# Setup block: the Pool engine's table-product loop over chunks and the semaphore that publishes its results to the other engines

A Trainium2 kernel in raw Bass, reviewed for correctness before it was run.

## The reference

~~~python
import numpy as np
import jax
import jax.numpy as jnp
def _softmax(x, axis=-1):
    return jax.nn.softmax(x, axis=axis)
def _gelu(x):
    return jax.nn.gelu(x, approximate=True)
def _silu(x):
    return jax.nn.silu(x)
def _sigmoid(x):
    return jax.nn.sigmoid(x)
def _layernorm(x, axis=-1, eps=1e-05):
    m = jnp.mean(x, axis=axis, keepdims=True)
    v = jnp.var(x, axis=axis, keepdims=True)
    return (x - m) / jnp.sqrt(v + eps)
def _scatter_add(tgt, idx, src, axis=0):
    return tgt.at[idx].add(src)
def _segment_sum(src, seg, n):
    return jax.ops.segment_sum(src, seg, n)
kernel_name = 'mk_vit_tower_cls_d1_tok_img4096_r4_efc593'
def setup_inputs(seed: int=0):
    np.random.seed(seed)
    _w = jnp.asarray
    def _rec_inputs():
        import jax
        import jax.numpy as jnp
        _rk = jax.random.key(seed)
        x = -0.00348982 + 0.707501 * jax.random.normal(jax.random.fold_in(_rk, 1), (64, 128, 64, 2), jnp.float32)
        cls_tok = 0.02 * jax.random.normal(jax.random.fold_in(_rk, 5), (1, 1, 1024), jnp.float32)
        return (x, cls_tok)
    x, cls_tok = _rec_inputs()
    def _L0_tok_setup():
        import jax, jax.numpy as jnp
        import numpy as np
        H, N, S, CH, LEN = (128, 64, 128, 1, 1024)
        def _s4d_kernel(log_dt, C, B, inv_A_real, A_imag, L):
            dt = jnp.exp(log_dt)
            Cc = C[..., 0] + 1j * C[..., 1]
            Bc = B[..., 0] + 1j * B[..., 1]
            A = -jnp.exp(inv_A_real) + 1j * A_imag
            rep = H // A.shape[0]
            A = jnp.tile(A, (rep, 1))
            Bc = jnp.tile(Bc, (rep, 1))
            dtA = A * dt[:, None]
            Cc = Bc[None, :, :] * Cc
            Cc = Cc * (jnp.exp(dtA) - 1.0) / A
            ell = jnp.arange(L, dtype=jnp.float32)
            V = jnp.exp(dtA[:, :, None] * ell)
            K = 2.0 * jnp.einsum('chn,hnl->chl', Cc, V).real
            return K.astype(jnp.float32)
        key = jax.random.key(seed)
        k1, k2 = jax.random.split(key, 2)
        log_dt = jax.random.uniform(k1, (H,), minval=float(np.log(0.001)), maxval=float(np.log(0.1))).astype(jnp.float32)
        inv_A_real = jnp.full((S, N), float(np.log(0.5)), dtype=jnp.float32)
        A_imag = jnp.tile((np.pi * jnp.arange(N, dtype=jnp.float32))[None, :], (S, 1))
        B = jnp.stack([jnp.ones((S, N), jnp.float32), jnp.zeros((S, N), jnp.float32)], axis=-1)
        C = (jax.random.normal(k2, (CH, H, N, 2)) * 0.5 ** 0.5).astype(jnp.float32)
        return {'log_dt': log_dt, 'C': C, 'B': B, 'inv_A_real': inv_A_real, 'A_imag': A_imag, 'L': LEN}
    _L0_tok_all = _L0_tok_setup()
    _L0_tok_in = {k: v for k, v in _L0_tok_all.items() if k in ('log_dt', 'B', 'inv_A_real', 'A_imag')}
    del _L0_tok_all
    def _L0_attn_setup():
        import jax, jax.numpy as jnp
        import numpy as np
        HID = 1024
        DM = 128
        DIN = 2 * DM
        DST = 16
        HD = 64
        NH = DIN // HD
        DCONV = 7
        CONV_DIM = DIN + 2 * DST
        DIN_PROJ = 2 * DIN + 2 * DST + 2 * NH
        SEQ, BATCH = (512, 4)
        def _causal_conv(x, w, b):
            y = jax.lax.conv_general_dilated(jnp.transpose(x, (0, 2, 1)), w, (1,), [(DCONV - 1, 0)], feature_group_count=CONV_DIM, dimension_numbers=('NCH', 'OIH', 'NCH'))
            return jnp.transpose(y, (0, 2, 1)) + b
        def _ssm_scan(x, dt, A, B, C):
            dA = jnp.exp(dt * A)
            dBx = dt[..., None] * x
            def step(h, t):
                dA_t, dBx_t, B_t, C_t = t
                h = dA_t[:, :, None, None] * h + dBx_t[..., None] * B_t[:, None, None, :]
                y = jnp.einsum('bhpn,bn->bhp', h, C_t)
                return (h, y)
            h0 = jnp.zeros((x.shape[0], NH, HD, DST), x.dtype)
            _, ys = jax.lax.scan(step, h0, (jnp.moveaxis(dA, 1, 0), jnp.moveaxis(dBx, 1, 0), jnp.moveaxis(B, 1, 0), jnp.moveaxis(C, 1, 0)))
            return jnp.moveaxis(ys, 0, 1)
        def _hydra(u, in_w, conv_w, conv_b, dt_bias, A_log, D, fcD_w, norm_w, out_w):
            b, l, _ = u.shape
            zxbcdt = u @ in_w.T
            z = zxbcdt[..., :DIN]
            xBC = zxbcdt[..., DIN:DIN + CONV_DIM]
            dt2 = zxbcdt[..., DIN + CONV_DIM:]
            dt_fw = jax.nn.softplus(dt2[..., :NH] + dt_bias)
            dt_bw = jax.nn.softplus(jnp.flip(dt2[..., NH:], 1) + dt_bias)
            xBC = jax.nn.silu(_causal_conv(xBC, conv_w, conv_b))
            xs = xBC[..., :DIN]
            Bm = xBC[..., DIN:DIN + DST]
            Cm = xBC[..., DIN + DST:]
            A = -jnp.exp(A_log)
            x4 = xs.reshape(b, l, NH, HD)
            y_fw = _ssm_scan(x4, dt_fw, A, Bm, Cm).reshape(b, l, DIN)
            y_bw = jnp.flip(_ssm_scan(jnp.flip(x4, 1), dt_bw, A, jnp.flip(Bm, 1), jnp.flip(Cm, 1)).reshape(b, l, DIN), 1)
            zero = jnp.zeros((b, 1, DIN), u.dtype)
            y = jnp.concatenate([zero, y_fw[:, :-1]], 1) + jnp.concatenate([y_bw[:, 1:], zero], 1)
            y = y + xs * jnp.repeat(xs @ fcD_w.T + D, HD, axis=-1)
            yz = y * jax.nn.silu(z)
            y = yz * jax.lax.rsqrt(jnp.mean(jnp.square(yz), -1, keepdims=True) + 1e-05) * norm_w
            return y @ out_w.T
        key = jax.random.key(seed)
        ks = jax.random.split(key, 12)
        rn = lambda k, shape, s=0.02: jax.random.normal(k, shape, jnp.float32) * s
        dt = jnp.exp(jax.random.uniform(ks[5], (NH,), jnp.float32, np.log(0.001), np.log(0.1)))
        return dict(x=jax.random.normal(ks[0], (SEQ, BATCH, HID), jnp.float32), w_down=rn(ks[1], (DM, HID)), b_down=jnp.zeros((DM,), jnp.float32), w_up=rn(ks[2], (HID, DM)), b_up=jnp.zeros((HID,), jnp.float32), gate1=jnp.asarray(0.6, jnp.float32), hy_in_w=rn(ks[3], (DIN_PROJ, DM)), hy_conv_w=rn(ks[4], (CONV_DIM, 1, DCONV), 0.2), hy_conv_b=jnp.zeros((CONV_DIM,), jnp.float32), hy_dt_bias=jnp.log(jnp.expm1(dt)), hy_A_log=jnp.log(jax.random.uniform(ks[6], (NH,), jnp.float32, 1.0, 16.0)), hy_D=jnp.ones((NH,), jnp.float32), hy_fcD_w=rn(ks[7], (NH, DIN)), hy_norm_w=jnp.ones((DIN,), jnp.float32), hy_out_w=rn(ks[8], (DM, DIN)))
    _L0_attn_all = _L0_attn_setup()
    _L0_attn_in = {k: v for k, v in _L0_attn_all.items() if k in ('w_down', 'b_down', 'w_up', 'b_up', 'gate1', 'hy_in_w', 'hy_conv_w', 'hy_conv_b', 'hy_dt_bias', 'hy_A_log', 'hy_D', 'hy_fcD_w', 'hy_norm_w', 'hy_out_w')}
    del _L0_attn_all
    def _L0_ffn_setup():
        import jax, jax.numpy as jnp
        import numpy as np
        SCALING = 32.0 / 16.0
        key = jax.random.key(seed)
        ks = jax.random.split(key, 7)
        B, T, D, O, R, E = (4, 512, 1024, 1024, 16, 8)
        x = jax.random.normal(ks[0], (B, T, D), dtype=jnp.float32)
        base_W = jax.random.normal(ks[1], (O, D), dtype=jnp.float32) * D ** (-0.5)
        base_b = jax.random.normal(ks[2], (O,), dtype=jnp.float32) * 0.01
        router_W = jax.random.normal(ks[3], (2 * E - 1, D), dtype=jnp.float32) * D ** (-0.5)
        router_b = jax.random.normal(ks[4], (2 * E - 1,), dtype=jnp.float32) * 0.01
        A = jax.random.normal(ks[5], (E, R, D), dtype=jnp.float32) * D ** (-0.5)
        Bm = jax.random.normal(ks[6], (E, O, R), dtype=jnp.float32) * R ** (-0.5)
        assigned_idx = 0
        others = [i for i in range(E) if i != assigned_idx]
        expert_map = jnp.array([assigned_idx] * E + others, dtype=jnp.int32)
        return {'x': x, 'base_W': base_W, 'base_b': base_b, 'router_W': router_W, 'router_b': router_b, 'A': A, 'B': Bm, 'expert_map': expert_map}
    _L0_ffn_all = _L0_ffn_setup()
    _L0_ffn_in = {k: v for k, v in _L0_ffn_all.items() if k in ('base_W', 'base_b', 'router_W', 'router_b', 'A', 'B', 'expert_map')}
    del _L0_ffn_all
    return {'x': x, 'cls_tok': cls_tok, 'L0_tok_log_dt': _L0_tok_in['log_dt'], 'L0_tok_B': _L0_tok_in['B'], 'L0_tok_inv_A_real': _L0_tok_in['inv_A_real'], 'L0_tok_A_imag': _L0_tok_in['A_imag'], 'L0_attn_w_down': _L0_attn_in['w_down'], 'L0_attn_b_down': _L0_attn_in['b_down'], 'L0_attn_w_up': _L0_attn_in['w_up'], 'L0_attn_b_up': _L0_attn_in['b_up'], 'L0_attn_gate1': _L0_attn_in['gate1'], 'L0_attn_hy_in_w': _L0_attn_in['hy_in_w'], 'L0_attn_hy_conv_w': _L0_attn_in['hy_conv_w'], 'L0_attn_hy_conv_b': _L0_attn_in['hy_conv_b'], 'L0_attn_hy_dt_bias': _L0_attn_in['hy_dt_bias'], 'L0_attn_hy_A_log': _L0_attn_in['hy_A_log'], 'L0_attn_hy_D': _L0_attn_in['hy_D'], 'L0_attn_hy_fcD_w': _L0_attn_in['hy_fcD_w'], 'L0_attn_hy_norm_w': _L0_attn_in['hy_norm_w'], 'L0_attn_hy_out_w': _L0_attn_in['hy_out_w'], 'L0_ffn_base_W': _L0_ffn_in['base_W'], 'L0_ffn_base_b': _L0_ffn_in['base_b'], 'L0_ffn_router_W': _L0_ffn_in['router_W'], 'L0_ffn_router_b': _L0_ffn_in['router_b'], 'L0_ffn_A': _L0_ffn_in['A'], 'L0_ffn_B': _L0_ffn_in['B'], 'L0_ffn_expert_map': _L0_ffn_in['expert_map']}
def reference(x, cls_tok, L0_tok_log_dt, L0_tok_B, L0_tok_inv_A_real, L0_tok_A_imag, L0_attn_w_down, L0_attn_b_down, L0_attn_w_up, L0_attn_b_up, L0_attn_gate1, L0_attn_hy_in_w, L0_attn_hy_conv_w, L0_attn_hy_conv_b, L0_attn_hy_dt_bias, L0_attn_hy_A_log, L0_attn_hy_D, L0_attn_hy_fcD_w, L0_attn_hy_norm_w, L0_attn_hy_out_w, L0_ffn_base_W, L0_ffn_base_b, L0_ffn_router_W, L0_ffn_router_b, L0_ffn_A, L0_ffn_B, L0_ffn_expert_map):
    import jax
    import jax.numpy as jnp
    def _L0_tok_ref(log_dt, C, B, inv_A_real, A_imag, L):
        import jax, jax.numpy as jnp
        import numpy as np
        H, N, S, CH, LEN = (128, 64, 128, 1, 1024)
        def _s4d_kernel(log_dt, C, B, inv_A_real, A_imag, L):
            dt = jnp.exp(log_dt)
            Cc = C[..., 0] + 1j * C[..., 1]
            Bc = B[..., 0] + 1j * B[..., 1]
            A = -jnp.exp(inv_A_real) + 1j * A_imag
            rep = H // A.shape[0]
            A = jnp.tile(A, (rep, 1))
            Bc = jnp.tile(Bc, (rep, 1))
            dtA = A * dt[:, None]
            Cc = Bc[None, :, :] * Cc
            Cc = Cc * (jnp.exp(dtA) - 1.0) / A
            ell = jnp.arange(L, dtype=jnp.float32)
            V = jnp.exp(dtA[:, :, None] * ell)
            K = 2.0 * jnp.einsum('chn,hnl->chl', Cc, V).real
            return K.astype(jnp.float32)
        return _s4d_kernel(log_dt, C, B, inv_A_real, A_imag, L)
    def _L0_attn_ref(x, w_down, b_down, w_up, b_up, gate1, hy_in_w, hy_conv_w, hy_conv_b, hy_dt_bias, hy_A_log, hy_D, hy_fcD_w, hy_norm_w, hy_out_w):
        import jax, jax.numpy as jnp
        import numpy as np
        HID = 1024
        DM = 128
        DIN = 2 * DM
        DST = 16
        HD = 64
        NH = DIN // HD
        DCONV = 7
        CONV_DIM = DIN + 2 * DST
        DIN_PROJ = 2 * DIN + 2 * DST + 2 * NH
        SEQ, BATCH = (512, 4)
        def _causal_conv(x, w, b):
            y = jax.lax.conv_general_dilated(jnp.transpose(x, (0, 2, 1)), w, (1,), [(DCONV - 1, 0)], feature_group_count=CONV_DIM, dimension_numbers=('NCH', 'OIH', 'NCH'))
            return jnp.transpose(y, (0, 2, 1)) + b
        def _ssm_scan(x, dt, A, B, C):
            dA = jnp.exp(dt * A)
            dBx = dt[..., None] * x
            def step(h, t):
                dA_t, dBx_t, B_t, C_t = t
                h = dA_t[:, :, None, None] * h + dBx_t[..., None] * B_t[:, None, None, :]
                y = jnp.einsum('bhpn,bn->bhp', h, C_t)
                return (h, y)
            h0 = jnp.zeros((x.shape[0], NH, HD, DST), x.dtype)
            _, ys = jax.lax.scan(step, h0, (jnp.moveaxis(dA, 1, 0), jnp.moveaxis(dBx, 1, 0), jnp.moveaxis(B, 1, 0), jnp.moveaxis(C, 1, 0)))
            return jnp.moveaxis(ys, 0, 1)
        def _hydra(u, in_w, conv_w, conv_b, dt_bias, A_log, D, fcD_w, norm_w, out_w):
            b, l, _ = u.shape
            zxbcdt = u @ in_w.T
            z = zxbcdt[..., :DIN]
            xBC = zxbcdt[..., DIN:DIN + CONV_DIM]
            dt2 = zxbcdt[..., DIN + CONV_DIM:]
            dt_fw = jax.nn.softplus(dt2[..., :NH] + dt_bias)
            dt_bw = jax.nn.softplus(jnp.flip(dt2[..., NH:], 1) + dt_bias)
            xBC = jax.nn.silu(_causal_conv(xBC, conv_w, conv_b))
            xs = xBC[..., :DIN]
            Bm = xBC[..., DIN:DIN + DST]
            Cm = xBC[..., DIN + DST:]
            A = -jnp.exp(A_log)
            x4 = xs.reshape(b, l, NH, HD)
            y_fw = _ssm_scan(x4, dt_fw, A, Bm, Cm).reshape(b, l, DIN)
            y_bw = jnp.flip(_ssm_scan(jnp.flip(x4, 1), dt_bw, A, jnp.flip(Bm, 1), jnp.flip(Cm, 1)).reshape(b, l, DIN), 1)
            zero = jnp.zeros((b, 1, DIN), u.dtype)
            y = jnp.concatenate([zero, y_fw[:, :-1]], 1) + jnp.concatenate([y_bw[:, 1:], zero], 1)
            y = y + xs * jnp.repeat(xs @ fcD_w.T + D, HD, axis=-1)
            yz = y * jax.nn.silu(z)
            y = yz * jax.lax.rsqrt(jnp.mean(jnp.square(yz), -1, keepdims=True) + 1e-05) * norm_w
            return y @ out_w.T
        x_init = x
        h = x @ w_down.T + b_down
        h = jnp.transpose(h, (1, 0, 2))
        h = jax.nn.gelu(h, approximate=False)
        xmid = h
        hp = (hy_in_w, hy_conv_w, hy_conv_b, hy_dt_bias, hy_A_log, hy_D, hy_fcD_w, hy_norm_w, hy_out_w)
        h = _hydra(h, *hp)
        h = _hydra(h, *hp)
        alpha = jax.nn.sigmoid(gate1)
        h = alpha * xmid + (1.0 - alpha) * h
        h = xmid + h
        h = h @ w_up.T + b_up
        return x_init + jnp.transpose(h, (1, 0, 2))
    def _L0_ffn_ref(x, base_W, base_b, router_W, router_b, A, B, expert_map):
        import jax, jax.numpy as jnp
        import numpy as np
        SCALING = 32.0 / 16.0
        E = A.shape[0]
        base_out = jnp.einsum('btd,od->bto', x, base_W) + base_b
        logits = jnp.einsum('btd,nd->btn', x, router_W) + router_b
        probs = jax.nn.softmax(logits, axis=-1)
        topk_p, topk_i = jax.lax.top_k(probs, E)
        mapped = expert_map[topk_i]
        onehot = (mapped[..., None] == jnp.arange(E)).astype(x.dtype)
        w = jnp.einsum('btk,btke->bte', topk_p, onehot)
        h = jnp.einsum('btd,erd->bter', x, A)
        lora = jnp.einsum('bter,eor->bto', h * w[..., None], B) * SCALING
        return base_out + lora
    h = _L0_tok_ref(L0_tok_log_dt, x, L0_tok_B, L0_tok_inv_A_real, L0_tok_A_imag, 1024)
    h = jnp.concatenate([jnp.broadcast_to(cls_tok, (h.shape[0], 1, h.shape[2])), h], axis=1)
    h = h + _L0_attn_ref(_layernorm(h, axis=-1), L0_attn_w_down, L0_attn_b_down, L0_attn_w_up, L0_attn_b_up, L0_attn_gate1, L0_attn_hy_in_w, L0_attn_hy_conv_w, L0_attn_hy_conv_b, L0_attn_hy_dt_bias, L0_attn_hy_A_log, L0_attn_hy_D, L0_attn_hy_fcD_w, L0_attn_hy_norm_w, L0_attn_hy_out_w)
    h = h + _L0_ffn_ref(_layernorm(h, axis=-1), L0_ffn_base_W, L0_ffn_base_b, L0_ffn_router_W, L0_ffn_router_b, L0_ffn_A, L0_ffn_B, L0_ffn_expert_map)
    return h
_drawn_inputs = setup_inputs
def setup_inputs(seed=0):
    import zlib
    import numpy as np
    out = dict(_drawn_inputs(seed))
    spreads = {'L0_tok_inv_A_real': (-0.6931471824645996, 0.2),
     'L0_attn_b_down': (0.0, 0.285),
     'L0_attn_b_up': (0.0, 0.1),
     'L0_attn_hy_conv_b': (0.0, 0.669),
     'L0_attn_hy_D': (1.0, 0.6),
     'L0_attn_hy_norm_w': (1.0, 0.6)}
    factors = {'L0_attn_hy_in_w': 4.988,
     'L0_attn_hy_conv_w': 8.0,
     'L0_attn_hy_dt_bias': 8.0,
     'L0_attn_hy_A_log': 8.0,
     'L0_attn_hy_fcD_w': 8.0,
     'L0_attn_hy_out_w': 5.183,
     'L0_ffn_base_b': 8.0,
     'L0_ffn_router_b': 7.275}
    for name, (base, spread) in spreads.items():
        noise = np.random.default_rng([zlib.crc32(name.encode()), seed]).standard_normal(out[name].shape)
        drawn = base * np.exp(spread * noise) if base else spread * noise
        out[name] = jnp.asarray(drawn.astype(out[name].dtype))
    for name, factor in factors.items():
        out[name] = (out[name] * factor).astype(out[name].dtype)
    return out
~~~

## The kernel before

This version failed with a data race:

~~~text
RaceCondition: Single-core race (core 0)
WRITE(dup) without proper synchronization with prior op READ(dup) which is Pool instruction #55, but this WRITE is only synchronized with Pool instructions through #54.
Prior Instruction I-176 :  PL TensorTensor wait:S[s_chain]>=4 out=[dt.float32@tab_set:[[2240, 128], [70, 16], [1, 16]]] in=[dt.float32@tab_set:[[2240, 128], [70, 16], [1, 16]], dt.float32@dup_set:[[512, 128], [1, 256]]] op=AluOpType.add 
Current Instruction I-180 :  PL TensorTensor out=[dt.float32@dup_set:[[512, 128], [1, 256]]] in=[dt.float32@Mt_set+256:[[512, 128], [1, 256]], dt.float32@v_be_set+16:[[128, 128], [1, 16], [0, 16]]] op=AluOpType.mult 
~~~

Parts that the change does not touch are left out, as marked.

~~~python
from contextlib import ExitStack
import numpy as np
import concourse.bass as bass
from concourse import mybir
F32 = mybir.dt.float32
F32R = mybir.dt.float32r
I32 = mybir.dt.int32
ALU = mybir.AluOpType
ACT = mybir.ActivationFunctionType
AX = mybir.AxisListType
P = 128
PI = float(np.pi)
EPS = 1e-5
ROUND = float(1.5 * 2 ** 23)
TURN = 6.283185
LOG1P = tuple(2.0 * c for c in (1.0000000039603822, 0.3333315734222377, 0.20012455115301675, 0.1398030151610831,
                                0.14089167577571976))
class Step:
    def __init__(self, sem, per, unit=1):
        self.sem, self.per, self.unit = sem, per, unit
    def after(self, eng, n, j=None):
        if isinstance(n, int) and n < 0:
# ... lines 23 to 25 left out
def build(nc, x, cls_tok, log_dt, tok_B, inv_A_real, A_imag, w_down, b_down, w_up, b_up, gate1, in_w,
          conv_w, conv_b, dt_bias, A_log, hy_D, fcD_w, norm_w, out_w, base_W, base_b, router_W, router_b,
          lora_A, lora_B, expert_map, out, pairs=64):
    CS, NHT, NST, _ = x.shape
    DM, HID = w_down.shape
    KC = HID // P
    DIN = out_w.shape[1]
    NH = A_log.shape[0]
    HD = DIN // NH
    DST = (conv_w.shape[0] - DIN) // 2
    TAPS = conv_w.shape[2]
    NE, RK, _ = lora_A.shape
    NR = router_W.shape[0]
    FW = HID + P + NR + 1
    HALF = HID // 2
    BCP = 48
    BIAS_ROWS, BIAS_LO = 64, 32
    TILES = pairs + 1
    CLS = pairs
    with ExitStack() as keep:
        def sb(name, shape, dt=F32, ctx=None):
            return (ctx or keep).enter_context(nc.sbuf_tensor(name, shape, dt))
        def sem(name):
            return keep.enter_context(nc.semaphore(name))
# ... lines 50 to 82 left out
        TP, TQ, TJR, TJI = slice(0, 16), slice(16, 32), slice(32, 48), slice(51, 67)
        TSR, TSI, NTAB = slice(48, 51), slice(67, 70), 70
        TCOS, TSIN = slice(32, 51), slice(51, 70)
        tables = nc.dram_tensor("tables", (NHT // 2, P, 2, NTAB), F32, kind="Internal").ap()
        T = sb("T", [P, 2, HID])
        HB = sb("HB", [P, 2, HID])
        Mt = sb("Mt", [P, 2 * NH, CS])
        GF = sb("GF", [P, 2, CS])
        GB = sb("GB", [P, 2, CS])
        U = sb("U", [P, 2, 2, P])
        banks = [keep.enter_context(nc.psum_tensor(f"bank{i}", [P, 512], F32)) for i in range(8)]
        with ExitStack() as tmp:
# ... lines 95 to 97 left out
            NS = len(stage)
# ... lines 99 to 130 left out
            HCH = 16
# ... lines 132 to 136 left out
            vim = Mt[:, :, :].rearrange("p a b -> p (a b)").rearrange("p (c h n) -> p c h n", c=2, h=HCH)
            px, py = (dup[:, 2 * k:2 * k + 2].rearrange("p a n r -> p (a n r)").rearrange("p (h n) -> p h n", h=HCH)
                      for k in range(2))
            pieces = [("w", o) for o in range(5)] + [("b", 0)] + [("w", o) for o in range(5, KC)] + \
                     [("A", 0), ("r", 0), ("d", 0), ("u", 0)]
            def tsem(name):
                return tmp.enter_context(nc.semaphore(name))
            s_ld = [tsem(f"s_ld{i}") for i in range(NS)]
            s_small, s_wt, s_hi, s_lo = tsem("s_small"), tsem("s_wt"), tsem("s_hi"), tsem("s_lo")
            s_first, s_tables, s_onehot = tsem("s_first"), tsem("s_tables"), tsem("s_onehot")
            s_pool, s_dve, s_act = tsem("s_pool"), tsem("s_dve"), tsem("s_act")
            s_zero, s_masks, s_consts = tsem("s_zero"), tsem("s_masks"), tsem("s_consts")
            s_bias, s_sel = tsem("s_bias"), tsem("s_sel")
            s_dup, s_par, s_tdt, s_exps = tsem("s_dup"), tsem("s_par"), tsem("s_tdt"), tsem("s_exps")
            s_sg, s_om, s_trig = tsem("s_sg"), tsem("s_om"), tsem("s_trig")
            s_albe, s_tab, s_vals, s_chain = tsem("s_albe"), tsem("s_tab"), tsem("s_vals"), tsem("s_chain")
            s_red, s_dec, s_sin, s_exp, s_kept = tsem("s_red"), tsem("s_dec"), tsem("s_sin"), tsem("s_exp"), tsem("s_kept")
            loaded, count = [], [0] * NS
            for n, (kind, _) in enumerate(pieces):
                count[n % NS] += 16 * (NE if kind == "b" else 1)
                loaded.append(count[n % NS])
            jobs = [([inw_s[:, 2, :], inw_s[:, 3, :]], P, wx[:, :].rearrange("p (a b) -> p a b", a=2), None, 1.0, -1),
                    ([inw_s[:, 0, :], inw_s[:, 1, :]], P, wz[:, :].rearrange("p (a b) -> p a b", a=2), None, 1.0, -1),
                    ([bc_s[0:BCP, :]], BCP, wbc[:, 0:BCP].unsqueeze(1), None, 1.0, -1),
                    ([dt_s[:, :]], 2 * NH, wbc[:, BCP:BCP + 2 * NH].unsqueeze(1), None, 1.0, -1),
                    ([fc_s[:, 0:P], fc_s[:, P:DIN]], NH, fcT[:, :, :], None, 1.0, -1),
                    ([ow_s[:, 0:P]], P, owT[:, 0:1, :], None, nw[:, 0:1], -1),
                    ([ow_s[:, P:DIN]], P, owT[:, 1:2, :], None, nw[:, 1:2], -1)]
            for n, (kind, o) in enumerate(pieces):
                rows = NR if kind == "r" else P
                for g in range(2):
                    ks = slice(4 * g, 4 * g + 4)
                    src = [stage[n % NS][0:rows, (4 * g + k) * P:(4 * g + k + 1) * P] for k in range(4)]
                    if kind in "wAr":
                        at = {"w": o * P, "A": HID, "r": HID + P}[kind]
                        jobs.append((src, rows, w_hi[:, ks, at:at + rows], w_lo[:, ks, at:at + rows], 1.0, n))
                    elif kind == "d":
                        jobs.append((src, rows, wdT[:, ks, :], None, 1.0, n))
                    else:
                        hi, lo = (wu_hi, wu_lo) if kind == "u" else (lb_hi, lb_lo)
                        hi, lo = (w[:, 512 * g:512 * g + 512].rearrange("p (a b) -> p a b", a=4) for w in (hi, lo))
                        jobs.append((src, rows, hi, lo, 1.0, n))
            splits = np.cumsum([j[3] is not None for j in jobs]).tolist()
            last_job = {j[5]: k for k, j in enumerate(jobs)}
            RING, SMALL_JOBS, PER_CHUNK = 4, 7, 3
            NSMALL, CHUNKS = 25, NHT // HCH
            block = tmp.enter_context(nc.Block())
            @block.sync
            def _(sp):
                def small(dst, src):
                    sp.dma_start(dst, src).then_inc(s_small, 16)
                sp.dma_start(ldt[:, :], log_dt.unsqueeze(0).broadcast_to([P, NHT])).then_inc(s_first, 16)
                sp.dma_start(ai_s[:, :], A_imag).then_inc(s_first, 16)
                sp.dma_start(ar_s[:, :], inv_A_real).then_inc(s_first, 16)
                sp.dma_start(b_s[:, :, :], tok_B).then_inc(s_first, 16)
                small(inw_s[:, :, :], in_w[0:4 * P, :].rearrange("(a p) d -> p a d", p=P))
                small(dt_s[:, :], in_w[2 * DIN + 2 * DST:2 * DIN + 2 * DST + 2 * NH, :])
                small(fc_s[:, :], fcD_w)
                small(ow_s[:, :], out_w)
                small(nw[:, 0:1], norm_w[0:P].unsqueeze(1))
                small(nw[:, 1:2], norm_w[P:DIN].unsqueeze(1))
                cwr = conv_w.rearrange("c a k -> c (a k)")
                for c in range(2):
                    small(cw[:, c, :], cwr[c * P:(c + 1) * P, :])
                    small(cb[:, c:c + 1], conv_b[c * P:(c + 1) * P].unsqueeze(1))
                small(bias_s[:, 0, :], b_up.unsqueeze(0).broadcast_to([BIAS_ROWS, HID]))
                small(bias_s[:, 1, :], base_b.unsqueeze(0).broadcast_to([BIAS_ROWS, HID]))
                small(rbias[:, :], router_b.unsqueeze(0).broadcast_to([P, NR]))
                small(emap[:, :], expert_map.unsqueeze(0).broadcast_to([P, NR]))
                small(dtb[:, :], dt_bias.unsqueeze(0).broadcast_to([P, NH]))
                small(alog[:, :], A_log.unsqueeze(0).broadcast_to([P, NH]))
                small(Dbc[:, :], hy_D.unsqueeze(0).broadcast_to([P, NH]))
                small(bdn[:, :], b_down.unsqueeze(1))
                small(gate[:, :], gate1.broadcast_to([P, 1]))
                sp.wait_ge(s_zero, 3)
                for k in range(2):
                    small(bc_s[32 * k:32 * k + DST, :], in_w[2 * DIN + DST * k:2 * DIN + DST * (k + 1), :])
                    small(cwb[32 * k:32 * k + DST, :], cwr[DIN + DST * k:DIN + DST * (k + 1), :])
                    small(cbb[32 * k:32 * k + DST, :], conv_b[DIN + DST * k:DIN + DST * (k + 1)].unsqueeze(1))
                for c in range(CHUNKS):
                    sp.wait_ge(s_tab, c + 1)
                    sp.wait_ge(s_vals, 4 * c + 4)
                    sp.dma_start(tables[c * HCH // 2:(c + 1) * HCH // 2].rearrange("t f b k -> f t b k"),
                                 tab[:, c % 2, :, :].rearrange("f (t b) k -> f t b k", b=2)).then_inc(s_kept, 16)
                sp.wait_ge(s_kept, 16 * CHUNKS)
            @block.gpsimd
            def _(pool):
                pool.memset(bc_s[:, :], 0.0).then_inc(s_zero, 1)
                pool.memset(cwb[:, :], 0.0).then_inc(s_zero, 1)
                pool.memset(cbb[:, :], 0.0).then_inc(s_zero, 1)
                pool.memset(half_pi[:, :], PI / 2).then_inc(s_tables, 1)
                pool.memset(ones[:, :], 1.0).then_inc(s_pool, 1)
                for t in (ident, earlier0, later0):
                    pool.memset(t[:, :], 0.0).then_inc(s_pool, 1)
                pool.wait_ge(s_pool, 4)
                pool.affine_select(out=ident[:, :], in_=ident[:, :], compare_op=ALU.not_equal, fill=1.0,
                                   base=0, pattern=[[-1, P]], channel_multiplier=1).then_inc(s_masks, 1)
                for b in range(2):
                    r = slice(CS * b, CS * (b + 1))
                    pool.wait_ge(s_masks, 1 + 4 * b)
                    for dst, cols, sign in ((earlier0, r, 1), (later0, r, -1), (m_gt, slice(0, CS), 1),
                                            (m_lt, slice(0, CS), -1)):
                        pool.affine_select(out=dst[r, cols], in_=ones[r, 0:CS], compare_op=ALU.is_gt, fill=0.0,
                                           base=0, pattern=[[-sign, CS]], channel_multiplier=sign).then_inc(s_masks, 1)
                pool.wait_ge(s_masks, 9)
                pool.affine_select(out=evm[:, :], in_=ones[:, 0:NST], compare_op=ALU.is_equal, fill=0.0,
                                   base=0, pattern=[[-2, NST]], channel_multiplier=1).then_inc(s_consts, 1)
                pool.iota(lst_i[:, 0:16], pattern=[[1, 16]], base=0, channel_multiplier=0).then_inc(s_consts, 1)
                pool.iota(lst_i[:, 16:32], pattern=[[16, 16]], base=0, channel_multiplier=0).then_inc(s_consts, 1)
                for k, s in enumerate((512, 256, 768)):
                    pool.iota(lst_i[:, 32 + k:33 + k], pattern=[[1, 1]], base=s,
                              channel_multiplier=0).then_inc(s_consts, 1)
                pool.memset(row_sel[:, :].bitcast(F32), 0.0).then_inc(s_sel, 1)
                pool.memset(up_bias[:, :].bitcast(F32), 0.0).then_inc(s_sel, 1)
                pool.memset(base_bias[:, :].bitcast(F32), 0.0).then_inc(s_sel, 1)
                pool.wait_ge(s_sel, 3)
                for k, row in enumerate((0, BIAS_LO)):
                    pool.memset(row_sel[row:row + 1, :].bitcast(F32), 1.0).then_inc(s_sel, 1)
                    pool.wait_ge(s_sel, 4 + k)
                pool.memset(half_neg[:, :], -0.5)
                pool.memset(GF[:, :, :], 0.0)
                pool.memset(GB[:, :, :], 0.0)
                pool.memset(U[:, :, :, :], 0.0)
                links = [0]
                def link(ins):
                    links[0] += 1
                    ins.then_inc(s_chain, 1)
                    pool.wait_ge(s_chain, links[0])
                TT = pool.tensor_tensor
                pool.memset(w_hi[:, :, FW - 1:FW].bitcast(F32), 0.0)
                pool.memset(w_lo[:, :, FW - 1:FW].bitcast(F32), 0.0)
                pool.wait_ge(s_small, 16 * NSMALL)
                link(pool.tensor_copy(emf[:, :], emap[:, :]))
                for e in range(NE):
                    pool.tensor_scalar(onehot[:, e, :], emf[:, :], float(e), None, ALU.is_equal).then_inc(s_onehot, 1)
                pool.wait_ge(s_onehot, NE)
                pool.wait_ge(s_bias, 2)
                for k, dst in enumerate((up_bias, base_bias)):
                    lo = slice(BIAS_LO, BIAS_ROWS)
                    link(TT(dst[lo, :], bias_s[lo, k, :], dst[lo, :].bitcast(F32), ALU.subtract))
                pool.wait_ge(s_albe, 1)
                for c in range(CHUNKS):
                    hs = slice(c * HCH, (c + 1) * HCH)
                    al, be = (v[n][:, hs].unsqueeze(2).broadcast_to([P, HCH, 16]) for n in ("al", "be"))
                    Vr, Vi, to = vre[:, c % 2], vim[:, c % 2], tab[:, c % 2]
                    pool.wait_ge(s_vals, 4 * c + 2)
                    if c > 1:
                        pool.wait_ge(s_kept, 16 * (c - 1))
                    TT(to[:, :, TP], Vr, al, ALU.mult)
                    TT(px, Vi, be, ALU.mult)
                    TT(to[:, :, TQ], Vr, be, ALU.mult)
                    link(TT(py, Vi, al, ALU.mult))
                    TT(to[:, :, TP], to[:, :, TP], px, ALU.add)
                    TT(to[:, :, TQ], to[:, :, TQ], py, ALU.subtract).then_inc(s_tab, 1)
            @block.tensor
            def _(pe):
                pe.wait_ge(s_masks, 1)
                pe.wait_ge(s_dup, 4)
                for k in range(4):
                    ins = pe.transpose(banks[7][:, k * P:(k + 1) * P], dup[:, k, :, :].rearrange("p a b -> p (a b)"),
                                       ident[:, :])
                ins.then_inc(s_par, 1)
                pe.wait_ge(s_small, 16 * NSMALL)
                for k, (src, m, _, lo, _, n) in enumerate(jobs):
                    if n >= 0:
                        pe.wait_ge(s_ld[n % NS], loaded[n])
                    if k >= RING:
                        pe.wait_ge(s_hi, k - RING + 1)
                        if splits[k - RING]:
                            pe.wait_ge(s_lo, splits[k - RING])
                    for c, a in enumerate(src):
                        ins = pe.transpose(banks[k % RING][:, c * m:(c + 1) * m], a, ident[0:m, 0:m])
                    ins.then_inc(s_wt, 1)
            @block.scalar
            def _(act):
                dram = {"w": lambda o: base_W[o * P:(o + 1) * P, :],
                        "A": lambda o: lora_A.rearrange("e r d -> (e r) d"),
                        "r": lambda o: router_W, "d": lambda o: w_down,
                        "u": lambda o: w_up.rearrange("(a p) d -> p a d", p=P)}
                def load(n):
                    kind, o = pieces[n]
                    st = stage[n % NS]
                    if n >= NS:
                        act.wait_ge(s_wt, last_job[n - NS] + 1)
                    if kind == "b":
                        st4 = st.rearrange("p (a e r) -> p a e r", a=KC, e=NE)
                        for e in range(NE):
                            act.dma_start(st4[:, :, e, :],
                                          lora_B[e].rearrange("(a p) r -> p a r", p=P)).then_inc(s_ld[n % NS], 16)
                        return
                    dst = st[0:NR, :] if kind == "r" else st
                    if kind == "u":
                        dst = st.rearrange("p (a d) -> p a d", a=KC)
                    act.dma_start(dst, dram[kind](o)).then_inc(s_ld[n % NS], 16)
                for n in range(NS):
                    load(n)
                act.wait_ge(s_first, 64)
                act.activation(v["t0"][:, :], ldt[:, :], ACT.Tanh, scale=1.0 / 16).then_inc(s_tdt, 1)
                act.wait_ge(s_par, 1)
                act.activation(v["t1"][:, :], banks[7][:, P:2 * P], ACT.Exp).then_inc(s_exps, 1)
                act.wait_ge(s_sg, 1)
                act.activation(v["t0"][:, :], v["sg"][:, :], ACT.Tanh, scale=0.5).then_inc(s_trig, 1)
                act.wait_ge(s_om, 1)
                act.activation(v["t2"][:, :], v["om"][:, :], ACT.Sin).then_inc(s_trig, 1)
                act.activation(v["t3"][:, :], v["om"][:, :], ACT.Sin, scale=0.5).then_inc(s_trig, 1)
                act.wait_ge(s_masks, 9)
                act.activation(earlier[:, :], earlier0[:, :], ACT.Copy)
                act.activation(later[:, :], later0[:, :], ACT.Copy)
                nxt, k = NS, 0
                def evacuate(k, nxt):
                    src, m, dst, lo, scale, n = jobs[k]
                    act.wait_ge(s_wt, k + 1)
                    cols = banks[k % RING][:, 0:len(src) * m].rearrange("p (a b) -> p a b", b=m)
                    act.activation(dst, cols, ACT.Copy, scale=scale).then_inc(s_hi, 1)
                    if n >= 0 and last_job[n] == k and nxt < len(pieces):
                        load(nxt)
                        nxt += 1
                    return nxt
                def waves(c):
                    act.wait_ge(s_red, c + 1)
                    if c > 1:
                        act.wait_ge(s_vals, 4 * (c - 1))
                    act.activation(sinv[:, c % 2], frac[:, c % 2], ACT.Sin, scale=-TURN).then_inc(s_sin, 1)
                    act.activation(cosv[:, c % 2], absf[:, c % 2], ACT.Sin, scale=-TURN,
                                   bias=half_pi[:, 0:1]).then_inc(s_sin, 1)
                def falls(c):
                    act.wait_ge(s_dec, c + 1)
                    if c > 1:
                        act.wait_ge(s_vals, 4 * (c - 1))
                    act.activation(decay[:, c % 2], rate[:, c % 2], ACT.Exp).then_inc(s_exp, 1)
                act.wait_ge(s_tables, 1)
                for c in range(CHUNKS):
# ... lines 369 to 375 left out
                        act.wait_ge(s_small, 16 * NSMALL)
                        act.wait_ge(s_sel, 3)
                        act.activation(alog[:, :], alog[:, :], ACT.Exp).then_inc(s_exps, 1)
                        act.activation(gt0[:, :], gate[:, :], ACT.Exp, scale=-1.0).then_inc(s_exps, 1)
                        act.activation(up_bias[0:BIAS_ROWS, :], bias_s[:, 0, :], ACT.Copy).then_inc(s_bias, 1)
                        act.activation(base_bias[0:BIAS_ROWS, :], bias_s[:, 1, :], ACT.Copy).then_inc(s_bias, 1)
                        while k < SMALL_JOBS:
                            nxt = evacuate(k, nxt)
                            k += 1
                    for _ in range(PER_CHUNK):
                        nxt = evacuate(k, nxt)
                        k += 1
                while k < len(jobs):
                    nxt = evacuate(k, nxt)
                    k += 1
            @block.vector
            def _(dve):
                cnt = [0]
                def link(ins):
                    cnt[0] += 1
                    ins.then_inc(s_dve, 1)
                    dve.wait_ge(s_dve, cnt[0])
                TT, TS, STT = dve.tensor_tensor, dve.tensor_scalar, dve.scalar_tensor_tensor
                V = {n: t[:, :] for n, t in v.items()}
                dve.wait_ge(s_consts, 6)
                link(dve.tensor_copy(lst[:, :], lst_i[:, :]))
                link(dve.tensor_reduce(evc[:, :], evm[:, :], AX.X, ALU.add))
                link(TS(odc[:, :], evc[:, :], -1.0, 1.0, ALU.mult, ALU.add))
                link(TT(sgn[:, :], odc[:, :], evc[:, :], ALU.subtract))
                dve.tensor_copy(lsp[:, 0:32], lst[:, 0:32])
                link(TS(lsp[:, 32:35], lst[:, 32:35], sgn[:, 0:1], None, ALU.mult))
                dve.wait_ge(s_first, 64)
                for k, src in enumerate((ai_s[:, :], ar_s[:, :], b_s[:, :, 0], b_s[:, :, 1])):
                    dve.tensor_copy(dup[:, k, :, :], src.unsqueeze(2).broadcast_to([P, NST, 2])).then_inc(s_dup, 1)
                dve.wait_ge(s_tdt, 1)
                link(TS(V["t2"], V["t0"], -1.0, 1.0, ALU.mult, ALU.add))
                link(dve.reciprocal(V["t3"], V["t2"]))
                link(STT(V["dt"], V["t0"], 1.0, V["t3"], ALU.add, ALU.mult))
                for _ in range(3):
                    link(TT(V["dt"], V["dt"], V["dt"], ALU.mult))
                dve.wait_ge(s_exps, 1)
                link(dve.tensor_copy(par[:, :, :], banks[7][:, :].rearrange("p (a b) -> p a b", a=4)))
                link(TS(V["ar"], V["t1"], -1.0, None, ALU.mult))
                TT(V["sg"], V["ar"], V["dt"], ALU.mult).then_inc(s_sg, 1)
                def reduce(arg, k, r):
                    c1 = 6.28125
                    c2 = float(np.floor((2 * np.pi - c1) * 2.0 ** 20) * 2.0 ** -20)
                    c3 = float(2 * np.pi - c1 - c2)
                    link(TS(k, arg, 0.5 / PI, ROUND, ALU.mult, ALU.add))
                    link(TS(k, k, ROUND, None, ALU.subtract))
                    link(STT(r, k, -c1, arg, ALU.mult, ALU.add))
                    link(STT(r, k, -c2, r, ALU.mult, ALU.add))
                    link(STT(r, k, -c3, r, ALU.mult, ALU.add))
                    return TS(r, r, 3.1415925, -3.1415925, ALU.min, ALU.max)
                ai, br, bi = par[:, 0, :], par[:, 2, :], par[:, 3, :]
                link(TT(V["t4"], ai, V["dt"], ALU.mult))
                reduce(V["t4"], V["er"], V["om"]).then_inc(s_om, 1)
                dve.wait_ge(s_om, 1)
                link(TS(omt[:, :], V["om"], 0.5 / PI, None, ALU.mult))
                def phases(c):
                    hs, b = slice(c * HCH, (c + 1) * HCH), c % 2
                    every = [P, HCH, NL]
                    if c > 1:
                        dve.wait_ge(s_exp, c - 1)
                        dve.wait_ge(s_sin, 2 * (c - 1))
                    link(TT(turns[:, :, :], lsp[:, :].unsqueeze(1).broadcast_to(every),
                            omt[:, hs].unsqueeze(2).broadcast_to(every), ALU.mult))
                    TT(rate[:, b], lst[:, :].unsqueeze(1).broadcast_to(every),
                       V["sg"][:, hs].unsqueeze(2).broadcast_to(every), ALU.mult).then_inc(s_dec, 1)
                    link(TS(near[:, :, :], turns[:, :, :], ROUND, None, ALU.add))
                    link(STT(frac[:, b], near[:, :, :], ROUND, turns[:, :, :], ALU.subtract, ALU.subtract))
                    STT(absf[:, b], frac[:, b], -1.0, frac[:, b], ALU.mult, ALU.max).then_inc(s_red, 1)
                def values(c):
                    b = c % 2
                    dve.wait_ge(s_sin, 2 * c + 2)
                    dve.wait_ge(s_exp, c + 1)
                    if c > 1:
                        dve.wait_ge(s_tab, c - 1)
                    TT(vre[:, b], cosv[:, b, :, 0:16], decay[:, b, :, 0:16], ALU.mult).then_inc(s_vals, 1)
                    TT(vim[:, b], sinv[:, b, :, 0:16], decay[:, b, :, 0:16], ALU.mult).then_inc(s_vals, 1)
                    if c > 1:
                        dve.wait_ge(s_kept, 16 * (c - 1))
                    TT(tab[:, b, :, TCOS], cosv[:, b, :, 16:35], decay[:, b, :, 16:35], ALU.mult).then_inc(s_vals, 1)
                    TT(tab[:, b, :, TSIN], sinv[:, b, :, 16:35], decay[:, b, :, 16:35], ALU.mult).then_inc(s_vals, 1)
                NL = 35
                phases(0)
                dve.wait_ge(s_trig, 3)
                link(TS(V["t1"], V["t0"], -1.0, 1.0, ALU.mult, ALU.add))
                link(dve.reciprocal(V["co"], V["t1"]))
                link(STT(V["t0"], V["t0"], 2.0, V["co"], ALU.mult, ALU.mult))
                link(TT(V["t3"], V["t3"], V["t3"], ALU.mult))
                link(TS(V["t3"], V["t3"], -2.0, None, ALU.mult))
                link(TS(V["co"], V["t3"], 1.0, None, ALU.add))
                link(TT(V["er"], V["t0"], V["co"], ALU.mult))
                link(TT(V["er"], V["er"], V["t3"], ALU.add))
                link(STT(V["ei"], V["t0"], 1.0, V["t2"], ALU.add, ALU.mult))
                link(TT(V["t1"], V["ar"], V["ar"], ALU.mult))
                link(TT(V["t0"], ai, ai, ALU.mult))
                link(TT(V["t1"], V["t1"], V["t0"], ALU.add))
                link(dve.reciprocal(V["t0"], V["t1"]))
                link(TT(V["t1"], V["er"], V["ar"], ALU.mult))
                link(TT(V["t2"], V["ei"], ai, ALU.mult))
                link(TT(V["t1"], V["t1"], V["t2"], ALU.add))
                link(TT(V["t2"], V["ei"], V["ar"], ALU.mult))
                link(TT(V["t3"], V["er"], ai, ALU.mult))
                link(TT(V["t2"], V["t2"], V["t3"], ALU.subtract))
                link(TT(V["t1"], V["t1"], V["t0"], ALU.mult))
                link(TT(V["t2"], V["t2"], V["t0"], ALU.mult))
                link(TT(V["t0"], bi, V["t2"], ALU.mult))
                link(TT(V["Gr"], br, V["t1"], ALU.mult))
                link(TT(V["Gr"], V["Gr"], V["t0"], ALU.subtract))
                link(TT(V["t0"], bi, V["t1"], ALU.mult))
                link(TT(V["Gi"], br, V["t2"], ALU.mult))
                link(TT(V["Gi"], V["Gi"], V["t0"], ALU.add))
                link(TS(V["t0"], V["Gi"], odc[:, 0:1], -2.0, ALU.mult, ALU.mult))
                link(TS(V["al"], V["Gr"], evc[:, 0:1], 2.0, ALU.mult, ALU.mult))
                link(TT(V["al"], V["al"], V["t0"], ALU.add))
                link(TS(V["t0"], V["Gi"], evc[:, 0:1], -2.0, ALU.mult, ALU.mult))
                link(TS(V["be"], V["Gr"], odc[:, 0:1], -2.0, ALU.mult, ALU.mult))
                TT(V["be"], V["be"], V["t0"], ALU.add).then_inc(s_albe, 1)
                nlo = [0]
                def second_parts(n):
                    for k, (src, m, dst, lo, _, _) in enumerate(jobs):
                        if lo is None or k < nlo[0]:
                            continue
                        if n == 0:
                            return
                        n -= 1
                        nlo[0] = k + 1
                        dve.wait_ge(s_hi, k + 1)
                        cols = banks[k % RING][:, 0:len(src) * m].rearrange("p (a b) -> p a b", b=m)
                        TT(lo, cols, dst.bitcast(F32), ALU.subtract).then_inc(s_lo, 1)
                for c in range(CHUNKS):
                    if c + 1 < CHUNKS:
                        phases(c + 1)
                    values(c)
                    second_parts(PER_CHUNK)
                    if c == 0:
                        dve.wait_ge(s_exps, 3)
                        link(TS(negA[:, :], alog[:, :], -1.0, None, ALU.mult))
                        link(TS(gate[:, :], gt0[:, :], 1.0, None, ALU.add))
                        link(dve.reciprocal(al1[:, :], gate[:, :]))
                        link(TS(be1[:, :], al1[:, :], -1.0, 1.0, ALU.mult, ALU.add))
                        link(TS(al1[:, :], al1[:, :], 1.0, None, ALU.add))
                second_parts(1000)
        T2 = sb("T2", [P, HID])
        XM = sb("XM", [P, P])
        carried = nc.dram_tensor("carried", (TILES, P, HID + P), F32, kind="Internal").ap()
        H0 = sb("H0", [P, HID])
        XHT = sb("XHT", [P, KC, P])
        XI = sb("XI", [P, 2, P])
        TB = sb("TB", [P, 2, 2, NTAB])
        XSW = sb("XSW", [P, NST, 2])
        XTC = sb("XTC", [P, 2, 2, CS])
        W = sb("W", [P, 2, 4, CS])
        WI = sb("WI", [P, 2, 3, CS])
        VB = sb("VB", [P, 2, 16, 16])
# ... lines 533 to 538 left out
        CX = sb("CX", [P, 2, 4, CS])
        CB = sb("CB", [BCP, 4, CS])
        XS = sb("XS", [P, 2 * 4 * CS])
        BT = sb("BT", [DST, 4 * CS])
        CT = sb("CT", [DST, 4 * CS])
        SZ = sb("SZ", [P, 512])
        SQ = sb("SQ", [P, 256])
        RF = sb("RF", [P, 2, 2 * NH, CS], F32R)
        RB = sb("RB", [P, 2, 2 * NH, CS], F32R)
        AS = sb("AS", [P, 2, 2, 2, NH], F32R)
        CR = sb("CR", [BCP, 4, CS])
        CM = sb("CM", [BCP, 3, 4, CS])
        NM1 = sb("NM1", [P, 1])
        NM2 = sb("NM2", [P, 1])
        GTS = sb("GTS", [P, 2, P], F32R)
        HWS = sb("HWS", [P, 2, P], F32R)
        EX = sb("EX", [P, 2 * NH, CS])
        NB = sb("NB", [P, 2 * NH, CS])
        NF = sb("NF", [P, 2 * NH, CS])
        YT = NF
        XD = sb("XD", [P, 2 * NH, HD])
        GT = sb("GT", [P, P])
        SP16 = {n: sb("sp_" + n, [P, 2, 2, NH]) for n in ("x", "a", "u", "z", "w", "p", "dt", "aa")}
        DD = sb("DD", [P, 2 * NH])
        SSQ = sb("SSQ", [P, 2])
        MS = sb("MS", [P, 2])
        RS = sb("RS", [P, 2])
# ... lines 566 to 569 left out
        XHI = sb("XHI", [P, 2, KC, P], F32R)
        XLO = sb("XLO", [P, 2, KC, P], F32R)
        LG = sb("LG", [P, NR])
        NM = sb("NM", [P, 1])
        EL = sb("EL", [P, NR])
        SE = sb("SE", [P, 1])
        RE = sb("RE", [P, 1])
        P8 = sb("P8", [P, 8])
        PQ = sb("PQ", [P, NR])
        PW = sb("PW", [P, NE, NR])
        WE = sb("WE", [P, NE])
        HW = sb("HW", [P, P])
# ... lines 582 to 587 left out
        NCONV, NDT, NSM = 2 * (TAPS - 1), 13, 8
# ... lines 589 to 595 left out
        S = {}
# ... lines 597 to 624 left out
        LOOP_FROM, LOOP_TO, LAST = 8, CLS - 2, TILES + 5
# ... lines 626 to 634 left out
        with nc.Block() as block:
# ... lines 636 to 691 left out
            def _(pool):
                def body(i, p):
                    A, A1, D = active(i, 0, CLS), active(i, 0, TILES), active(i, 4, TILES)
                    H, G = active(i, 1, TILES + 2), active(i, 2, TILES + 2)
# ... lines 696 to 793 left out
            def _(act):
                def copy(dst, src, name, scale=1.0):
                    inc(act.activation(dst, src, ACT.Copy, scale=scale), name)
                def body(i, p):
                    A, A1 = active(i, 0, CLS), active(i, 0, TILES)
                    D, E = active(i, 4, TILES), active(i, 5, TILES)
                    H, G = active(i, 1, TILES + 2), active(i, 2, TILES + 2)
# ... lines 801 to 964 left out
            def _(dve):
                TT, TS, STT = dve.tensor_tensor, dve.tensor_scalar, dve.scalar_tensor_tensor
                def body(i, p):
                    A, A1 = active(i, 0, CLS), active(i, 0, TILES)
                    D, E = active(i, 4, TILES), active(i, 5, TILES)
                    H, G = active(i, 1, TILES + 2), active(i, 2, TILES + 2)
# ... lines 971 to 1018 left out
                    def kernel_p():
                        if A:
                            wait_x(dve, i, p)
                            wait(dve, i - 1, km=2)
                            inc(TT(VB[:, :, :, :], TB[:, p, :, TP].unsqueeze(2).broadcast_to([P, 2, 16, 16]),
                                   TB[:, p, :, TJR].unsqueeze(3).broadcast_to([P, 2, 16, 16]), ALU.mult), "v1")
                    def kernel_sum():
# ... lines 1026 to 1286 left out
            def _(pe):
                mm, tr = pe.matmul, pe.transpose
                def body(i, p):
                    A, A1 = active(i, 0, CLS), active(i, 0, TILES)
                    D, E = active(i, 4, TILES), active(i, 5, TILES)
                    H, G = active(i, 1, TILES + 2), active(i, 2, TILES + 2)
# ... lines 1293 to 1523 left out
                UP, TURN_A, TURN_D = range(3)
                iterations(pe, body)
_INS = ["x", "cls_tok", "L0_tok_log_dt", "L0_tok_B", "L0_tok_inv_A_real", "L0_tok_A_imag", "L0_attn_w_down",
# ... lines 1527 to 1530 left out
def kernel(**inputs):
# ... lines 1532 to 1535 left out
    for name in _INS:
# ... lines 1537 to 1540 left out
        args.append(nc.dram_tensor(f"in_{name}", a.shape, mybir.dt.from_np(a.dtype), kind="ExternalInput").ap())
    steps, rows, states, _ = inputs["x"].shape
    shape = (steps, rows + 1, inputs["cls_tok"].shape[-1])
    args.append(nc.dram_tensor("out_0", shape, F32, kind="ExternalOutput").ap())
# ... lines 1545 to 1548 left out
~~~

## The change

The Pool engine multiplies the powers of the SSM poles by the coefficients `al` and `be`, one chunk of 16 heads at a time, with the scratch halves `px` and `py` of `dup`. Each chunk's two closing instructions now both count on `s_tab`. Pool waits for both before it starts the next chunk, so the scratch can be used again. The SP and Vector waits on `s_tab` are rescaled to two counts per chunk.

~~~diff
--- before.py
+++ after.py
@@ -213,9 +213,9 @@
                     small(bc_s[32 * k:32 * k + DST, :], in_w[2 * DIN + DST * k:2 * DIN + DST * (k + 1), :])
                     small(cwb[32 * k:32 * k + DST, :], cwr[DIN + DST * k:DIN + DST * (k + 1), :])
                     small(cbb[32 * k:32 * k + DST, :], conv_b[DIN + DST * k:DIN + DST * (k + 1)].unsqueeze(1))
                 for c in range(CHUNKS):
-                    sp.wait_ge(s_tab, c + 1)
+                    sp.wait_ge(s_tab, 2 * c + 2)
                     sp.wait_ge(s_vals, 4 * c + 4)
                     sp.dma_start(tables[c * HCH // 2:(c + 1) * HCH // 2].rearrange("t f b k -> f t b k"),
                                  tab[:, c % 2, :, :].rearrange("f (t b) k -> f t b k", b=2)).then_inc(s_kept, 16)
                 sp.wait_ge(s_kept, 16 * CHUNKS)
@@ -285,10 +285,11 @@
                     TT(to[:, :, TP], Vr, al, ALU.mult)
                     TT(px, Vi, be, ALU.mult)
                     TT(to[:, :, TQ], Vr, be, ALU.mult)
                     link(TT(py, Vi, al, ALU.mult))
-                    TT(to[:, :, TP], to[:, :, TP], px, ALU.add)
+                    TT(to[:, :, TP], to[:, :, TP], px, ALU.add).then_inc(s_tab, 1)
                     TT(to[:, :, TQ], to[:, :, TQ], py, ALU.subtract).then_inc(s_tab, 1)
+                    pool.wait_ge(s_tab, 2 * c + 2)
             @block.tensor
             def _(pe):
                 pe.wait_ge(s_masks, 1)
                 pe.wait_ge(s_dup, 4)
@@ -449,9 +450,9 @@
                     b = c % 2
                     dve.wait_ge(s_sin, 2 * c + 2)
                     dve.wait_ge(s_exp, c + 1)
                     if c > 1:
-                        dve.wait_ge(s_tab, c - 1)
+                        dve.wait_ge(s_tab, 2 * (c - 1))
                     TT(vre[:, b], cosv[:, b, :, 0:16], decay[:, b, :, 0:16], ALU.mult).then_inc(s_vals, 1)
                     TT(vim[:, b], sinv[:, b, :, 0:16], decay[:, b, :, 0:16], ALU.mult).then_inc(s_vals, 1)
                     if c > 1:
                         dve.wait_ge(s_kept, 16 * (c - 1))
~~~

## The check

The check is the build for the chip, then a run in the instruction-level simulator with its race detector on. The run must end, and the outputs must be finite and agree with the reference within bounds. The ways it can end:

A. it passes
B. a data race: two accesses to the same memory (SBUF, PSUM or DRAM) that nothing orders, a PSUM bank conflict among them
C. a semaphore race: a wait that different increments can meet, or an increment or clear that is not ordered with a wait and can change what the wait sees
D. deadlock or hang: instructions wait on each other for ever, whether the build finds the cycle, the simulator stops, or the run times out
E. NaN or inf turns up in an output or on the way
F. wrong values: finite, but they differ from the reference by more than the check allows
G. a read of memory that was never written or still holds another tile's data, or an access out of bounds
H. the build refuses the kernel: no space, an operand or instruction that the hardware rules do not allow, or a check of the builder such as low-precision accumulation
I. the chip stops the program with an error

## The review, before the run

**Reported race.** `px` is read by `TT(to[:, :, TP], to[:, :, TP], px, ALU.add)` and overwritten one trip later by `TT(px, Vi, be, ALU.mult)`. Formerly Pool's last wait on its own instructions before that write was the `link` on `py`, which precedes the read. Now the add and the subtract each raise `s_tab`, and `pool.wait_ge(s_tab, 2 * c + 2)` ends the trip. This covers `px`, read by the add, and `py`, read by the subtract. A wait or an explicit drain is needed: the race report has the write synchronized with Pool instructions only through #54, and the read is #55.

**Inside a trip.** Four products run with no wait between them, but they write four separate places: TP, TQ, `px` and `py`. The `link` on the fourth orders all of them before the add and the subtract. The race report itself counts Pool instructions "through #54", so a wait on the fourth covers the first three. The add and the subtract touch disjoint columns and different scratch.

**Counts of `s_tab`.** `CHUNKS` is 128/16 = 8, so the final value is 16. After trip c the value is 2c+2.
- SP waits for 2c+2 before it stores chunk c. The first store needs 2, the last 16.
- Vector overwrites `vre`/`vim` half c%2 at chunk c and needs trip c-2 finished, which is 2(c-2)+2 = 2(c-1), as written. At c=2 that is 2, at c=7 it is 12.
- Pool's adds and subtracts alone increment the semaphore, in order, so no other increment can meet these waits. No wait in the visible code keeps the old scale.

**`s_vals`.** Vector gives four per chunk. Pool's 4c+2 covers `vre` and `vim`. SP's 4c+4 covers the cosine and sine columns. ACT's 4(c-1) covers the last reads of `sinv`, `cosv` and `decay` in the same half.

**`frac`, `absf`, `rate`.** Their reuse waits on `s_exp` c-1 and `s_sin` 2(c-1), which are ACT's reads two chunks back. `turns` and `near` are single, but every reader is linked before the next write.

**`tab`.** Pool writes columns 0:32 and Vector 32:70. Both wait for `s_kept` 16(c-1) before they reuse a half, which is the store of chunk c-2.

**Deadlock.** Trip c of Pool needs values(c) and store c-2. Values(c) needs trip c-2 and store c-2. Store c-2 needs trip c-2 and values(c-2). Every edge points back in chunk order. The new Pool wait depends only on instructions already issued. In the job ring, job k needs the second part of job k-4, if it has one, which belongs to an earlier chunk's group of three, so that does not close a cycle either.

**`dup` against its first users.** PE's transposes raise `s_par`, ACT waits for it, Vector waits for `s_exps`, and Pool waits for `s_albe`. The chain orders Pool's first scratch write.

**Values.** P = Vr·al + Vi·be and Q = Vr·be − Vi·al are the two parts wanted for P·cos + Q·sin. The change alters no arithmetic, operand shape or dtype.

**Least trusted place.** `s_kept` is one semaphore, yet the stores of chunks c-2 and c-1 can be in flight together, because SP does not wait between them. The Trainium skill's "DMA: Bandwidth & Descriptors" warns that a later transfer's early engine counts can fill an earlier wait. With numbers, Pool's wait for 16 at c=2 could be met by counts from stores 0 and 1 mixed. Each store is about 573 KB, or roughly 3.5 µs by that page's fit. A chunk costs Vector about 7 µs by estimate, so the overlap is unlikely in time, and both stores leave one queue in order. It remains a chip hazard and some risk of a semaphore report.

The earlier run stopped at chunk 1, so most of the waits for c>1 and the main block have not been shown clean here. The main block is mostly not visible, but the change does not touch it.

Chances: A 0.71, B 0.11, C 0.06, D 0.02, E 0.01, F 0.05, G 0.02, H 0.01, I 0.01.

Forecast: A.

## The result

The version failed with a semaphore race.

~~~text
SemaphoreRace: DVE (I-811) waits for semaphore $136 s_kept >= 16, which can be met by SP (I-84) (incremented it to 16) and also by SP (I-87) (incremented it to 32): on hardware the wait may pass after either.
~~~

## The repair

A later version passed the same check. Against the failing version:

~~~diff
--- before.py
+++ after.py
@@ -144,19 +144,20 @@
             s_ld = [tsem(f"s_ld{i}") for i in range(NS)]
             s_small, s_wt, s_hi, s_lo = tsem("s_small"), tsem("s_wt"), tsem("s_hi"), tsem("s_lo")
             s_first, s_tables, s_onehot = tsem("s_first"), tsem("s_tables"), tsem("s_onehot")
             s_pool, s_dve, s_act = tsem("s_pool"), tsem("s_dve"), tsem("s_act")
             s_zero, s_masks, s_consts = tsem("s_zero"), tsem("s_masks"), tsem("s_consts")
             s_bias, s_sel = tsem("s_bias"), tsem("s_sel")
             s_dup, s_par, s_tdt, s_exps = tsem("s_dup"), tsem("s_par"), tsem("s_tdt"), tsem("s_exps")
             s_sg, s_om, s_trig = tsem("s_sg"), tsem("s_om"), tsem("s_trig")
             s_albe, s_tab, s_vals, s_chain = tsem("s_albe"), tsem("s_tab"), tsem("s_vals"), tsem("s_chain")
-            s_red, s_dec, s_sin, s_exp, s_kept = tsem("s_red"), tsem("s_dec"), tsem("s_sin"), tsem("s_exp"), tsem("s_kept")
+            s_red, s_dec, s_sin, s_exp = tsem("s_red"), tsem("s_dec"), tsem("s_sin"), tsem("s_exp")
+            s_kept = [tsem(f"s_kept{i}") for i in range(2)]
             loaded, count = [], [0] * NS
             for n, (kind, _) in enumerate(pieces):
                 count[n % NS] += 16 * (NE if kind == "b" else 1)
                 loaded.append(count[n % NS])
             jobs = [([inw_s[:, 2, :], inw_s[:, 3, :]], P, wx[:, :].rearrange("p (a b) -> p a b", a=2), None, 1.0, -1),
                     ([inw_s[:, 0, :], inw_s[:, 1, :]], P, wz[:, :].rearrange("p (a b) -> p a b", a=2), None, 1.0, -1),
                     ([bc_s[0:BCP, :]], BCP, wbc[:, 0:BCP].unsqueeze(1), None, 1.0, -1),
                     ([dt_s[:, :]], 2 * NH, wbc[:, BCP:BCP + 2 * NH].unsqueeze(1), None, 1.0, -1),
                     ([fc_s[:, 0:P], fc_s[:, P:DIN]], NH, fcT[:, :, :], None, 1.0, -1),
@@ -211,20 +212,21 @@
                 sp.wait_ge(s_zero, 3)
                 for k in range(2):
                     small(bc_s[32 * k:32 * k + DST, :], in_w[2 * DIN + DST * k:2 * DIN + DST * (k + 1), :])
                     small(cwb[32 * k:32 * k + DST, :], cwr[DIN + DST * k:DIN + DST * (k + 1), :])
                     small(cbb[32 * k:32 * k + DST, :], conv_b[DIN + DST * k:DIN + DST * (k + 1)].unsqueeze(1))
                 for c in range(CHUNKS):
                     sp.wait_ge(s_tab, 2 * c + 2)
                     sp.wait_ge(s_vals, 4 * c + 4)
                     sp.dma_start(tables[c * HCH // 2:(c + 1) * HCH // 2].rearrange("t f b k -> f t b k"),
-                                 tab[:, c % 2, :, :].rearrange("f (t b) k -> f t b k", b=2)).then_inc(s_kept, 16)
-                sp.wait_ge(s_kept, 16 * CHUNKS)
+                                 tab[:, c % 2, :, :].rearrange("f (t b) k -> f t b k", b=2)).then_inc(s_kept[c % 2], 16)
+                for k in range(2):
+                    sp.wait_ge(s_kept[k], 16 * CHUNKS // 2)
             @block.gpsimd
             def _(pool):
                 pool.memset(bc_s[:, :], 0.0).then_inc(s_zero, 1)
                 pool.memset(cwb[:, :], 0.0).then_inc(s_zero, 1)
                 pool.memset(cbb[:, :], 0.0).then_inc(s_zero, 1)
                 pool.memset(half_pi[:, :], PI / 2).then_inc(s_tables, 1)
                 pool.memset(ones[:, :], 1.0).then_inc(s_pool, 1)
                 for t in (ident, earlier0, later0):
                     pool.memset(t[:, :], 0.0).then_inc(s_pool, 1)
@@ -275,19 +277,19 @@
                     lo = slice(BIAS_LO, BIAS_ROWS)
                     link(TT(dst[lo, :], bias_s[lo, k, :], dst[lo, :].bitcast(F32), ALU.subtract))
                 pool.wait_ge(s_albe, 1)
                 for c in range(CHUNKS):
                     hs = slice(c * HCH, (c + 1) * HCH)
                     al, be = (v[n][:, hs].unsqueeze(2).broadcast_to([P, HCH, 16]) for n in ("al", "be"))
                     Vr, Vi, to = vre[:, c % 2], vim[:, c % 2], tab[:, c % 2]
                     pool.wait_ge(s_vals, 4 * c + 2)
                     if c > 1:
-                        pool.wait_ge(s_kept, 16 * (c - 1))
+                        pool.wait_ge(s_kept[c % 2], 16 * (c // 2))
                     TT(to[:, :, TP], Vr, al, ALU.mult)
                     TT(px, Vi, be, ALU.mult)
                     TT(to[:, :, TQ], Vr, be, ALU.mult)
                     link(TT(py, Vi, al, ALU.mult))
                     TT(to[:, :, TP], to[:, :, TP], px, ALU.add).then_inc(s_tab, 1)
                     TT(to[:, :, TQ], to[:, :, TQ], py, ALU.subtract).then_inc(s_tab, 1)
                     pool.wait_ge(s_tab, 2 * c + 2)
             @block.tensor
             def _(pe):
@@ -449,19 +451,19 @@
                 def values(c):
                     b = c % 2
                     dve.wait_ge(s_sin, 2 * c + 2)
                     dve.wait_ge(s_exp, c + 1)
                     if c > 1:
                         dve.wait_ge(s_tab, 2 * (c - 1))
                     TT(vre[:, b], cosv[:, b, :, 0:16], decay[:, b, :, 0:16], ALU.mult).then_inc(s_vals, 1)
                     TT(vim[:, b], sinv[:, b, :, 0:16], decay[:, b, :, 0:16], ALU.mult).then_inc(s_vals, 1)
                     if c > 1:
-                        dve.wait_ge(s_kept, 16 * (c - 1))
+                        dve.wait_ge(s_kept[c % 2], 16 * (c // 2))
                     TT(tab[:, b, :, TCOS], cosv[:, b, :, 16:35], decay[:, b, :, 16:35], ALU.mult).then_inc(s_vals, 1)
                     TT(tab[:, b, :, TSIN], sinv[:, b, :, 16:35], decay[:, b, :, 16:35], ALU.mult).then_inc(s_vals, 1)
                 NL = 35
                 phases(0)
                 dve.wait_ge(s_trig, 3)
                 link(TS(V["t1"], V["t0"], -1.0, 1.0, ALU.mult, ALU.add))
                 link(dve.reciprocal(V["co"], V["t1"]))
                 link(STT(V["t0"], V["t0"], 2.0, V["co"], ALU.mult, ALU.mult))
                 link(TT(V["t3"], V["t3"], V["t3"], ALU.mult))
~~~

## Why

The fault is the single semaphore `s_kept`, raised by every store of `tab`, together with waits for a partial count of it. SP's loop issues one store per chunk, each ending in `.then_inc(s_kept, 16)`. It waits for `s_tab` and `s_vals` between stores, but never for the previous store.

Vector and Pool both use `wait_ge(s_kept, 16 * (c - 1))` from chunk 2 on. The intent of the expression is "the store of chunk c-2 has finished". What it tests is only a total.

The message fits chunk 2. On Vector, a wait for exactly 16 occurs only at c = 2, because 16 * (2 - 1) = 16 and later chunks wait for 32 to 96.

At that point Vector has already issued its instructions of `values(1)`, which bring `s_vals` to 8. Before this wait it has waited for `s_tab` 2 * (2 - 1) = 2, which is Pool's trip 0 only. SP's store of chunk 1 needs `s_tab` 4 and `s_vals` 8. Nothing makes that store wait for Vector's `s_kept` wait, and nothing makes it wait for the end of store 0.

Store 2 cannot take part. It needs `s_vals` 12, and the last two of those counts come from Vector's writes after the wait. The increments to 16 and to 32 are therefore stores 0 and 1, SP's I-84 and I-87. Either can meet a wait for 16. Passing the wait does not prove that store 0 has finished reading half 0 of `tab`, which Vector overwrites next.

The change under review did not write these lines. The previous run stopped on `dup` in Pool's trip 1, as the operands `Mt_set+256` and `v_be_set+16` show. The `s_kept` waits of Pool and Vector begin at c = 2. Curing the scratch race let the run reach the older fault.

The repair gives each half of `tab` its own semaphore:
- The declaration makes `s_kept` a list of two.
- SP's store raises `s_kept[c % 2]`.
- Pool and Vector wait for `16 * (c // 2)` on `s_kept[c % 2]`.
- SP's closing wait becomes 64 on each, for four stores apiece.

At c = 2 the wait is 16 on semaphore 0, and only store 0 can have raised it. At c = 7 it is 48 on semaphore 1, from stores 1, 3 and 5.

Store c needs `s_tab` 2c+2 and `s_vals` 4c+4. Those counts follow the Pool and Vector waits of chunk c, and those waits require store c-2 to be complete. At most one store per semaphore is ever in flight, so the count again identifies the store. This cures the missing order rather than hiding it.

Every hunk of the repair belongs to this cure. The `s_tab` rescaling and the `px`/`py` wait stay as they were, and the later version passed with them.

The message does not show whether stores 0 and 1 overlapped in time in the failing run; it says only that both can meet the wait. Pool's wait at c = 2 has the same form, but the tool named only Vector's.

## On a chip

Yes, it could do harm: by the Trainium skill's "DMA: Bandwidth & Descriptors", a transfer's engines each post their own count, and a wait can pass on early counts of a later transfer that shares the semaphore, which was seen on trn2 as stale data in another program. Here Vector or Pool could then overwrite half 0 of `tab` while store 0 still reads it, leaving wrong rows in `tables`. How often the two stores would overlap on a chip was not run.

## The review in hindsight

The review found the fault and its first occurrence, then chose A. Under "Least trusted place" it wrote that "Pool's wait for 16 at c=2 could be met by counts from stores 0 and 1 mixed", which is the same ambiguity that the tool reported for Vector's wait.

It kept "some risk of a semaphore report", but played it down with "the overlap is unlikely in time, and both stores leave one queue in order". Estimated durations are not ordering, and stores issued in order on one queue need not complete in order. The page it cited says so. A semaphore race asks what can meet the wait, and the code answers that: SP has no wait on `s_kept` inside its loop, and Vector's waits before chunk 2's `s_kept` wait do not exclude store 1. C deserved far more than 0.06.

An earlier step also went wrong. The `tab` paragraph accepted `s_kept` 16(c-1) as "the store of chunk c-2", taking a total for the identity of one transfer. The `s_ld` list, one semaphore per stage slot, stood in the same block as the pattern that `s_kept` lacked.

The review's reading of the `s_tab` counts and the `px`/`py` wait held up. It also noted that most of the waits for c>1 had not yet been shown clean.

## What to carry to other kernels

For every wait on a semaphore raised by DMAs, list the transfers that can be issued before the wait passes. If the wait is for less than the count that all the listed transfers reach together, and one beyond the wait's count can be issued before the counted ones have finished, the count does not say which one finished; give each buffer slot its own semaphore, and check that no later transfer on that semaphore can be issued before the wait has passed or the counted ones have finished. Do not close such a doubt with estimated durations or with issue order on one queue. When a change cures a fault that stopped the run early, re-check the waits that only later loop trips reach.
